# A change to a kernel

A Trainium2 kernel in Tile. Each change is traced through the code before it is run; then its result is given, and at the end why.

## The kernel

This version passes the check below. Parts that the changes do not touch are left out, as marked.

~~~python
# ... lines 1 to 4 stand in the diff
from concourse import mybir
from concourse.bass import ds
from concourse.masks import make_identity
from concourse._compat import with_exitstack
F32 = mybir.dt.float32
BF16 = mybir.dt.bfloat16
I32 = mybir.dt.int32
U32 = mybir.dt.uint32
AF = mybir.ActivationFunctionType
ALU = mybir.AluOpType
AX = mybir.AxisListType
PSUM = bass.MemoryType.PSUM
DRAM = bass.MemoryType.DRAM
P = 128
J = 17
BIG = 1.0e30
LN_EPS = 1e-5
SB = 4
NC = 4
BINS = P // NC
CH = 4
PIECE = 6
def bins_of_degrees(lam):
    return max(0, int(lam - 3.0 * lam ** 0.5))
# ... lines 29 to 44 stand in the diff
    tc: tile.TileContext,
    x: bass.AP,
    src: bass.AP,
    dst: bass.AP,
    etype: bass.AP,
    ntype: bass.AP,
    Wk: bass.AP,
    Wq: bass.AP,
    Wv: bass.AP,
    Wa: bass.AP,
    Watt: bass.AP,
    Wmsg: bass.AP,
    pri: bass.AP,
    skip: bass.AP,
    ln_g: bass.AP,
    ln_b: bass.AP,
    ff_w: bass.AP,
    ff_b: bass.AP,
    out: bass.AP,
):
    nc = tc.nc
    N, D = out.shape
    NP = x.shape[0]
    NT = NP // P
    EC = src.shape[1]
    NCH = EC // J
    L, TY, _, _ = Wk.shape
    _, H, RT, HS, _ = Watt.shape
    HP = H // 2
    TG = RT // 16
    TC = TY // NC
    LOW = bins_of_degrees(P * EC / N)
    CB, MB = len(OWN_SLOTS), len(MIXED_SLOTS)
    KB = list(OWN_SLOTS) * NC + list(MIXED_SLOTS)
    NB = len(KB)
    MIXED0 = NC * CB * P
    NR = NB * P
    TOP = NC * CB
# ... lines 83 to 87 left out
    assert KB[TOP] == OWN + RK * REST and RK * REST * H <= P and REST == 2
    PAD = P * EC + P
    STB0 = 4
    NEAR = 64
# ... lines 92 to 100 stand in the diff
    tabs = [dram.tile([NP * RT, 2 * D], F32, name=f"tab{l}") for l in range(L)]
    kvs = dram.tile([PAD, 1], I32, name="kvs")
    typed = dram.tile([NB, P], BF16, name="typed")
    hqx = dram.tile([NR, 3 * D], F32, name="hqx")
    hqd, xrd = hqx[:, :2 * D], hqx[:, 2 * D:]
    qrd = dram.tile([NR, D], F32, name="qrd")
    ident = keep.tile([P, P], F32, name="ident")
    make_identity(nc, ident)
# ... lines 109 to 117 left out
    row2 = keep.tile([P, TG, NB], I32, name="row2")
    alpha = keep.tile([P, L, NB], F32, name="alpha")
    beta = keep.tile([P, L, NB], F32, name="beta")
    over = keep.tile([1, 1], I32, name="over")
    deepest = keep.tile([1, 1], I32, name="deepest")
    tyr = keep.tile([NB, P], BF16, name="tyr")
# ... lines 124 to 131 stand in the diff
    gt = wts.tile([P, L, D], F32, name="gt")
    bt = wts.tile([P, L, D], F32, name="bt")
    ffw = wts.tile([P, D], F32, name="ffw")
    ffb = wts.tile([1, D], F32, name="ffb")
    one_row = wts.tile([1, P], F32, name="one_row")
# ... lines 137 to 151 stand in the diff
        first = nc.vector.tensor_scalar(prit, prit, 1.0 / float(HS) ** 0.5, None, op0=ALU.mult)
        nc.vector.tensor_tensor(bdk, bdk, prit.unsqueeze(2).to_broadcast([P, RT, 2 * HS]),
# ... lines 154 to 163 stand in the diff
            nc.sync.dma_start(bt[:, l], ln_b[l:l + 1, :].to_broadcast([P, D]))
        nc.sync.dma_start(ffw, ff_w)
        nc.sync.dma_start(ffb, ff_b.unsqueeze(0))
        nc.vector.memset(one_row, 1.0)
    def superblocks(n):
# ... lines 169 to 171 left out
    def superblocks_of_slots(many):
        def cuts(n, k):
# ... lines 174 to 177 left out
            for first in range(1, min(SB, n) + 1):
                for rest in cuts(n - first, k - 1):
                    yield (first, *rest)
# ... lines 181 to 185 left out
    def behind(what, other):
        tc.add_manual_dep(
# ... lines 188 to 190 left out
            reason="not wanted sooner")
    stream = {}
    class Held:
        def __init__(self, engine):
            self.engine = engine
        def __getattr__(self, name):
            issue = getattr(self.engine, name)
            def held(*args, **kwargs):
                put = issue(*args, **kwargs)
# ... lines 200 to 208 left out
    on = On()
    def rows(ap, i0, k):
# ... lines 211 to 218 left out
        for _ in linear_steps(pool, types, ntb, hT, n, outs):
            pass
    def linear_steps(pool, types, ntb, hT, n, outs):
        types = list(types)
        some = 2 if len(types) > TC else TC
        for t0 in range(0, len(types), some):
# ... lines 225 to 230 left out
            if t != types[-1]:
                yield
    def linear_of(pool, nps, types, ntb, hT, n, w):
        types = list(types)
        some, ps = 2 if len(types) > TC else TC, None
        for t0 in range(0, len(types), some):
            xms = list(masked(pool, types[t0:t0 + some], ntb, hT, n))
            yield
            if ps is None:
                ps = nps.tile([P, SB * P], F32, name="nb")
            for t, xm in xms:
                on.tensor.matmul(ps[:, :n], w[:, t, :], xm[:, :n],
                                 start=(t == types[0]), stop=(t == types[-1]))
            if t != types[-1]:
                yield
        return ps
    def transposed(nps, src_of, k):
        tr = nps.tile([P, SB * P], F32, name="nb")
# ... lines 249 to 258 stand in the diff
                        "p b (t c) -> p b t c", t=16)
                    for b in range(w):
                        s = slice((hp + b) * 2 * HS, (hp + b + 1) * 2 * HS)
                        stream[nc.tensor] = nc.tensor.matmul(
                            pt[:, b], yT[s, i * P:(i + 1) * P], bd[s, tt, :],
                            start=True, stop=True)
                    c0 = half * D + hp * 2 * HS
                    to = st[:, :, c0:c0 + w * 2 * HS].rearrange("p t (b c) -> p b t c", b=w)
                    if hp in share:
# ... lines 268 to 274 stand in the diff
    pp2 = prep.enter_context(tc.tile_pool(name="prep2", bufs=2))
    pps = prep.enter_context(tc.tile_pool(name="prep_ps", bufs=1, space=PSUM))
    dsti = pp.tile([P, EC], I32, name="dsti")
    srci = pp.tile([P, EC], I32, name="srci")
    eti = pp.tile([P, EC], I32, name="eti")
    kvi = pp.tile([P, EC], I32, name="kvi")
    nxt = pp.tile([P, 1], I32, name="nxt")
# ... lines 282 to 296 stand in the diff
    nodef = pp.tile([P, NT], F32, name="nodef")
    colf = pp.tile([P, P], F32, name="colf")
    rowf = pp.tile([P, 1], F32, name="rowf")
    nc.gpsimd.iota(colf, pattern=[[1, P]], base=0, channel_multiplier=0,
                   allow_small_or_imprecise_dtypes=True)
    nc.gpsimd.iota(rowf, pattern=[[0, 1]], base=0, channel_multiplier=1,
                   allow_small_or_imprecise_dtypes=True)
    nc.gpsimd.iota(nodef, pattern=[[P, NT]], base=0, channel_multiplier=1,
# ... lines 305 to 315 stand in the diff
             for j in range(BINS)]
    for j in range(BINS):
        if j == 0 or rooms[j] != rooms[j - 1]:
            nc.gpsimd.memset(caps[:, j:], float(rooms[j]))
# ... lines 320 to 325 left out
    wide = TY * NT
    half = wide // 2
    ntrf = pp.tile([NT, P], F32, name="ntrf")
    nc.vector.tensor_copy(ntrf, ntr)
    nt_ps = pps.tile([P, NT], F32, name="ps")
    nc.tensor.transpose(nt_ps, ntrf, ident[:NT, :NT])
    above = pp.tile([P, P], F32, name="above")
    nc.vector.tensor_scalar(above, colf, rowf, None, op0=ALU.is_gt)
    above_b = pp.tile([P, P], BF16, name="above_b")
    nc.vector.tensor_copy(above_b, above)
    upto_b = pp.tile([P, P], BF16, name="upto_b")
    nc.vector.tensor_scalar(upto_b, above, -1.0, None, op0=ALU.add)
    ones_b = pp.tile([P, P], BF16, name="ones_b")
# ... lines 339 to 350 stand in the diff
    nc.vector.tensor_copy(colb, colf)
    below = pp.tile([P, P], F32, name="below")
    nc.vector.tensor_scalar(below, colf, rowf, None, op0=ALU.is_lt)
    c_pss = [tnb.tile([P, SB * P], F32, name="tb") for _ in range(2)]
    b_pss = [tnb.tile([P, SB * P], F32, name="tb") for _ in range(2)]
    for m, pss in ((ones_b, c_pss), (upto_b, b_pss)):
# ... lines 357 to 374 stand in the diff
    placeb = pp.tile([P, NT], BF16, name="placeb")
# ... lines 376 to 402 stand in the diff
        old = spans(t - 1)[1] if t else spans(t)[0]
        n = spans(t)[1] - old
        xg = tp.tile([P, XB, D], F32, name="xg", bufs=2) if n else None
        for i in range(n):
            nc.gpsimd.indirect_dma_start(
                out=xg[:, i, :], out_offset=None, in_=x,
                in_offset=bass.IndirectOffsetOnAxis(ap=inv[:, old + i:old + i + 1], axis=0))
        fetched.append(xg)
    fetch(0)
    falls = pp.tile([P, EC], F32, name="falls", tag="lo")
    nc.vector.tensor_tensor(falls[:, :EC - 1], dsti[:, :EC - 1], dsti[:, 1:], op=ALU.is_gt)
    nc.vector.tensor_tensor(falls[:, EC - 1:], dsti[:, EC - 1:], nxt, op=ALU.is_gt)
    nfalls = pp.tile([P, 2], F32, name="nfalls")
    nc.vector.tensor_reduce(nfalls[:, 0:1], falls, axis=AX.X, op=ALU.add)
    lowest = pp.tile([P, 1], F32, name="lowest")
    nc.vector.tensor_copy(lowest, dsti[:, 0:1])
    nc.vector.tensor_scalar(nfalls[:, 1:2], dsti[:, EC - 1:], lowest, None, op0=ALU.subtract)
    nc.vector.tensor_scalar(nfalls[:, 1:2], nfalls[:, 1:2], float(NEAR), None, op0=ALU.is_ge)
    nc.vector.tensor_tensor(nfalls[:, 0:1], nfalls[:, 0:1], nfalls[:, 1:2], op=ALU.max)
    nf_ps = pps.tile([P, 1], F32, name="ps")
    nc.tensor.matmul(nf_ps, ones, nfalls[:, 0:1], start=True, stop=True)
    nc.vector.scalar_tensor_tensor(kvi, srci, float(RT), eti, op0=ALU.mult, op1=ALU.add)
    nfi = pp.tile([1, 1], I32, name="nfi")
# ... lines 426 to 440 stand in the diff
        nc.sync.dma_start(sk, skip[l:l + 1, :].to_broadcast([P, TY]))
        nc.scalar.activation(sk, sk, AF.Sigmoid)
        sks.append(sk)
    prep_order.close()
    shift_t = pp.tile([P, TY], I32, name="shift_t")
    odd = pp.tile([P, 1], F32, name="odd")
    is_row = pp.tile([P, 2], F32, name="is_row")
    def settled():
        nc.vector.tensor_tensor(first_t[:, 0], first_t[:, 0], base_t[:, 0], op=ALU.subtract)
        nc.vector.tensor_scalar(first_t[:, 1], first_t[:, 0], 0.0, None, op0=ALU.max)
        nc.vector.tensor_tensor(first_t[:, 1], first_t[:, 1], base_t[:, 1], op=ALU.min)
        nc.vector.tensor_copy(shift_t, first_t[:, 1])
# ... lines 453 to 458 stand in the diff
                                    op1=ALU.mult)
    def ordered(got, deg):
        tot_ps = pps.tile([P, NT], F32, name="ps")
        nc.tensor.matmul(tot_ps, ones, deg, start=True, stop=True)
# ... lines 463 to 465 left out
        pre_ps = pps.tile([P, NT], F32, name="ps")
        nc.tensor.matmul(pre_ps, above, deg, start=True, stop=True)
        ptr = pp.tile([P, NT], F32, name="ptr")
        yield
        nc.vector.tensor_tensor_scan(ptr, ones[:, :NT], tot, 0.0, op0=ALU.mult, op1=ALU.add)
        nc.vector.tensor_tensor(ptr, ptr, tot, op=ALU.subtract)
        nc.vector.tensor_tensor(ptr, ptr, pre_ps, op=ALU.add)
        got.append((deg, ptr))
        yield
    sorted_first = []
    def degrees_any(got):
        loi = pp.tile([P, EC], I32, name="loi", tag="lo")
        hii = pp.tile([P, EC], I32, name="hii", tag="srci")
        lob = pp.tile([P, EC], BF16, name="lob", tag="eti")
        hib = pp.tile([P, EC], BF16, name="hib", tag="onehot")
        nc.vector.tensor_single_scalar(loi, dsti, P - 1, op=ALU.bitwise_and)
        nc.vector.tensor_single_scalar(hii, dsti, 7, op=ALU.arith_shift_right)
        nc.vector.tensor_copy(lob, loi)
        nc.vector.tensor_copy(hib, hii)
# ... lines 485 to 492 stand in the diff
                                    colb[:, :NT].unsqueeze(1).to_broadcast([P, J, NT]),
                                    op=ALU.is_equal)
            for j in range(J):
                sorted_first.append(
                    nc.tensor.matmul(deg_ps, ol[:, j, :], oh[:, j, :], start=(c == 0 and j == 0),
                                     stop=(c == NCH - 1 and j == J - 1)))
        nc.vector.tensor_copy(deg_far, deg_ps)
        yield from ordered(got, deg_far)
    def degrees(got):
        rel = pp.tile([P, EC + NEAR], F32, name="rel", tag="lo")
        nc.vector.tensor_scalar(rel[:, :EC], dsti, lowest, None, op0=ALU.subtract)
        nc.vector.tensor_scalar(rel[:, EC:], colf[:, :NEAR], -1.0, float(NEAR - 1),
                                op0=ALU.mult, op1=ALU.add)
        nid = pp.tile([P, NEAR], I32, name="nid")
        nc.vector.tensor_scalar(nid, rel[:, EC:], lowest, None, op0=ALU.add)
        parts = pp.tile([P, 2, NEAR], I32, name="nidparts")
        nc.vector.tensor_single_scalar(parts[:, 0], nid, P - 1, op=ALU.bitwise_and)
        nc.vector.tensor_single_scalar(parts[:, 1], nid, 7, op=ALU.arith_shift_right)
        sums = pp.tile([P, EC], F32, name="sums", tag="eti")
        near, ends = sums[:, :NEAR], sums[:, NEAR:2 * NEAR + 1]
        at = sums[:, 3 * NEAR:5 * NEAR].rearrange("p (a c) -> p a c", a=2)
# ... lines 514 to 516 left out
        for c0 in range(0, NEAR, 8):
# ... lines 518 to 529 left out
        deg_ps = pps.tile([P, NT], F32, name="ps")
        counted = []
        def counts(c0):
            sl = slice(c0, c0 + SB)
            ol = pp2.tile([P, SB, P], BF16, name="ol", tag="oc")
# ... lines 535 to 537 left out
            oh = pp2.tile([P, SB, NT], BF16, name="oh", tag="rh", bufs=1)
# ... lines 539 to 547 left out
        def summed():
            c0, ol, ov = counted.pop(0)
# ... lines 550 to 553 left out
        for c0 in range(0, NEAR, SB):
# ... lines 555 to 568 left out
    with tc.If(unsorted > 0):
        found = []
        for _ in degrees_any(found):
# ... lines 572 to 576 left out
        with tc.For_i(0, EC, 1) as j:
# ... lines 578 to 582 left out
            c0 = pp.tile([P, 1], I32, name="c0")
            nc.gpsimd.indirect_dma_start(
                out=c0, out_offset=None, in_=cnt[:],
                in_offset=bass.IndirectOffsetOnAxis(ap=pair[:, 0:1], axis=0))
            dr_ps = pps.tile([P, P], F32, name="ps")
            nc.tensor.transpose(dr_ps, df.to_broadcast([P, P]), ident)
            same = pp.tile([P, P], F32, name="same")
# ... lines 590 to 595 left out
            nc.vector.tensor_reduce(n_prior, prior, axis=AX.X, op=ALU.add)
            c0f = pp.tile([P, 1], F32, name="c0f")
            nc.vector.tensor_copy(c0f, c0)
# ... lines 599 to 603 left out
            nc.vector.tensor_scalar(last, n_prior, 1.0, n_same, op0=ALU.add, op1=ALU.is_equal)
            spare = pp.tile([P, 1], F32, name="spare")
            nc.vector.tensor_scalar(spare, rowf, float(NP), None, op0=ALU.add)
# ... lines 607 to 609 left out
            nc.vector.tensor_tensor(to, df, spare, op=ALU.add)
            nc.gpsimd.indirect_dma_start(
                out=cnt[:], out_offset=bass.IndirectOffsetOnAxis(ap=to[:, 0:1], axis=0),
                in_=c1, in_offset=None)
# ... lines 614 to 620 stand in the diff
    nc.sync.dma_start(kvs[:P * EC, 0].rearrange("(p j) -> p j", p=P), kvi)
    nc.sync.dma_start(kvs[P * EC:, :], zrow)
    for r in range(N * RT, NP * RT, P):
        n = min(P, NP * RT - r)
        nc.sync.dma_start(tabs[1][r:r + n, :], zeros[:n])
    with tc.manual_schedule(engines={mybir.EngineType.Pool, *engines}):
        def rank_order():
            found = []
            yield from degrees(found)
            deg, ptr = found[0]
            real = pp.tile([P, NT], F32, name="real")
            nc.vector.tensor_scalar(real, nodef, float(N), None, op0=ALU.is_lt)
            nc.vector.tensor_tensor(deg, deg, real, op=ALU.mult)
            clsi = pp.tile([P, NT], I32, name="clsi")
            nc.vector.tensor_single_scalar(clsi, nti, TC.bit_length() - 1,
                                           op=ALU.arith_shift_right)
# ... lines 637 to 651 left out
            row_ps = pps.tile([P, P], F32, name="ps")
# ... lines 653 to 703 left out
            rank = pp.tile([P, NT], F32, name="rank")
# ... lines 705 to 709 left out
                c_ps = pps.tile([P, SB, P], F32, name="ps")
# ... lines 711 to 755 left out
            say_ps = pps.tile([P, 4, NB], F32, name="ps")
            told = []
            def tell():
                i0, k, ol, ov = told.pop(0)
# ... lines 760 to 762 left out
            for n, (i0, k) in enumerate(superblocks(NT)):
                sl = slice(i0, i0 + k)
                pool, tags = (pp, ("eti", "lo")) if n % 2 else (pp2, ("rl", "rv"))
                ol = pool.tile([P, SB, P], F32, name="ol", tag=tags[0], bufs=1)
# ... lines 767 to 769 left out
                oh = pp2.tile([P, SB, NB], F32, name="rh", bufs=1)
# ... lines 771 to 796 left out
            some = pp.tile([P, NB], I32, name="some")
            nc.vector.tensor_scalar(some, meta[:, 0], -1.0, float(NP - 1),
                                    op0=ALU.add, op1=ALU.min)
            ty_ps = pps.tile([NB, P], F32, name="ps")
# ... lines 801 to 806 left out
            beside = limits_of(meta, full, rest_at)
            stored = []
            for i0, k in superblocks(NB):
                for b in range(i0, i0 + k):
                    nc.gpsimd.indirect_dma_start(
                        out=ell[:, KO[b]:KO[b] + (OWN if b == TOP else KB[b])], out_offset=None,
                        in_=kvs[:],
                        in_offset=bass.IndirectOffsetOnAxis(ap=start[:, b:b + 1], axis=0))
# ... lines 815 to 822 left out
                for i in range(k):
                    nc.gpsimd.indirect_dma_start(
                        out=xr[:, i, :], out_offset=None, in_=x,
                        in_offset=bass.IndirectOffsetOnAxis(ap=some[:, i0 + i:i0 + i + 1], axis=0))
# ... lines 827 to 830 left out
                if i0 <= TOP < i0 + k:
                    for _ in beside:
                        pass
                    nc.gpsimd.indirect_dma_start(
                        out=ell[:, KO[TOP] + OWN:KO[TOP] + OWN + REST], out_offset=None, in_=kvs[:],
                        in_offset=bass.IndirectOffsetOnAxis(ap=rest_at[0][:, 0:1], axis=0))
            nc.sync.dma_start(*stored.pop())
            yield "done"
        def limits_of(meta, full, rest_at):
# ... lines 840 to 847 left out
            row_ps = pps.tile([P, 2], F32, name="ps")
# ... lines 849 to 865 left out
            of_ps = pps.tile([P, P + 2], F32, name="ps")
# ... lines 867 to 879 left out
            onehot = pp.tile([P, NB, TY], F32, name="onehot")
# ... lines 881 to 904 left out
            two_ps = pps.tile([2, P], F32, name="ps")
# ... lines 906 to 909 left out
            mt_ps = pps.tile([1, 2], F32, name="ps")
# ... lines 911 to 915 left out
        ranking = rank_order()
        held = {}
        def first0(got):
            n = spans(0)[1]
            assert HI[0] == 0 and HI[1] <= WIN == n * P
            xg = fetched.pop(0)
            hT, kT, vT = (tp.tile([P, w], F32, name=name)
# ... lines 923 to 925 left out
            for i0, k in ((0, 1), (1, n - 1)):
                sl = slice(i0 * P, (i0 + k) * P)
                tr = tnb.tile([P, SB * P], F32, name="tb")
                for i in range(k):
                    put = nc.tensor.transpose(tr[:, i * P:(i + 1) * P], xg[:, i0 + i, :], ident)
# ... lines 931 to 936 left out
                    ps = tnb.tile([P, SB * P], F32, name="tb")
# ... lines 938 to 944 left out
        def linears0(got, t):
            b0, b1, _ = spans(t)
            old = spans(t - 1)[1]
            n = b1 - old
            xg = fetched.pop(0)
# ... lines 950 to 953 left out
            hT, kT, vT = (tp.tile([P, w], F32, name=name)
                          for name, w in (("hT", WB * P), ("kT", WC), ("vT", WC)))
            if t + 1 < TY and HI[t + 1] - LO[t] > WIN:
                for yT in (kT, vT):
                    nc.gpsimd.memset(yT[:, WIN:HI[t + 1] - LO[t]], 0.0)
            was = spans(t - 1)[0] * P
            for to, of, end in ((hT, held[0], old * P), (kT, held[1], HI[t]),
                                (vT, held[2], HI[t])):
                nc.vector.tensor_copy(to[:, :end - LO[t]], of[:, LO[t] - was:end - was])
            yield
            for i0 in range(0, n, SB):
                k = min(SB, n - i0)
                tr = tnb.tile([P, SB * P], F32, name="tb")
                for i in range(k):
                    nc.tensor.transpose(tr[:, i * P:(i + 1) * P], xg[:, i0 + i, :], ident)
# ... lines 969 to 975 stand in the diff
                nc.tensor.matmul(ps, wkqv[:, i, t, :], hT[:, ds(at, WIN)], start=True, stop=True)
                yield
                if i:
                    nc.vector.tensor_copy(yT[:, ds(at, WIN)], ps)
                else:
                    nc.scalar.copy(yT[:, ds(at, WIN)], ps)
                yield
            held.clear()
# ... lines 984 to 1018 stand in the diff
            pass
    prep.close()
    def arm(fast):
# ... lines 1022 to 1031 left out
        nps = ctx2.enter_context(tc.tile_pool(name="nps", bufs=2 if fast else 5, space=PSUM))
        turn, held = [0], None
        if fast:
            hold_ps = ctx2.enter_context(tc.tile_pool(name="hold", bufs=1, space=PSUM))
            held = hold_ps.tile([P, 2, SB * P], F32, name="held")
# ... lines 1037 to 1062 left out
            by = npl.tile([NB, SB, P], BF16, name="by")
# ... lines 1064 to 1085 left out
        def queries0(got, i0, k, types):
# ... lines 1087 to 1092 left out
            hT = transposed(nps, lambda i: hr[:, i, :], k)
# ... lines 1094 to 1105 left out
        def edges(l):
# ... lines 1107 to 1145 left out
                ps = tps.tile([P, 2, SB * P], F32, name="tb")[:, 0, :n]
                nc.tensor.matmul(ps, by, what, start=True, stop=True)
                nc.scalar.copy(to, ps)
            def finished(s, i, chunks, kvt, a, sums, den):
                i0, k, _ = sbs[s]
                K = KB[i0 + i]
                av = a[:, :K, :]
                rest = None
                if i0 + i == TOP:
                    rest, chunks = kvt[-1], chunks[:-1]
# ... lines 1156 to 1177 left out
                on.vector.tensor_reduce(den[:, i, :], w.rearrange("p k h -> p h k"),
                                        axis=AX.X, op=ALU.add)
                acc = held[:, 0].rearrange("p (k c) -> p k c", k=CH)
                wide = acc.shape[1]
# ... lines 1182 to 1219 left out
                on.vector.tensor_reduce(sums[:, i, :], acc.rearrange("p k c -> p c k"),
                                        axis=AX.X, op=ALU.add)
# ... lines 1222 to 1253 left out
            for s, (i0, k, types) in enumerate(sbs):
# ... lines 1255 to 1260 left out
                for i in range(k):
# ... lines 1262 to 1270 left out
                    def step(end=False):
# ... lines 1272 to 1520 left out
                def store(tg, st, b=i0 + i):
                    late.append([8, (tg, st, b)])
# ... lines 1523 to 1535 left out
        def edges_any(l):
            with tc.tile_pool(name="sp", bufs=1) as sp:
# ... lines 1538 to 1548 left out
                left = sp.tile([P, NB], F32, name="left")
# ... lines 1550 to 1617 left out
                    def store(tg, st, b=i0 + i):
                        nc.sync.dma_start(
                            tabs[0].rearrange("(n g t) c -> g n (t c)", g=TG, t=16)[
                                tg, b * P:(b + 1) * P, :],
                            st.rearrange("p t c -> p (t c)"))
# ... lines 1623 to 1652 left out
def kernel(**inputs):
# ... lines 1654 to 1671 left out
    for name, a in given.items():
        arrays[f"in_{name}_dram"] = a
        args.append(nc.dram_tensor(f"in_{name}_dram", a.shape, mybir.dt.from_np(a.dtype),
                                   kind="ExternalInput").ap())
    args.append(nc.dram_tensor("out_0_dram", (n, d), F32, kind="ExternalOutput").ap())
# ... lines 1677 to 1680 left out
~~~

## The check

Each version is built for the chip and then run in the instruction-level simulator with its race detector on. The run must end, and the outputs must be finite and agree with the reference within bounds. A version can fail by a data race, a semaphore race, a deadlock, NaN or inf, wrong values, a read of memory that it has not written, or a refusal by the build. The simulator fills memory that was never written with NaN and refuses most reads of bytes that still belong to an earlier tile. Tile gives a tile its slot at its first write; tiles of one tag take their slots in the order in which the code first writes them, while other ready work may be reordered; a deadlock over slots is found when the kernel is built.

## Change 1, to the kernel above

~~~diff
--- before.py
+++ after.py
@@ -1,4 +1,3 @@
-import itertools
 from contextlib import ExitStack
 import concourse.bass as bass
 import concourse.tile as tile
@@ -29,16 +28,20 @@
 OWN_SLOTS = (25, 21, 19, 18, 17, 16, 15, 15, 14, 12, 11)
 MIXED_SLOTS = (42, 20, 16, 14, 9)
 OWN, REST = 26, 2
+AHEAD = 4
 def windows_of_types(n, pad, types, width):
     import math
+    gone = P * (1.0 - (1.0 - 1.0 / types) ** (n // P))
     low, high = [0], [0]
     for t in range(1, types):
         share = t / types
-        mean, dev = pad + n * share, math.sqrt(n * share * (1 - share))
+        mean = pad + n * share - gone * min(t, AHEAD)
+        dev = math.sqrt(n * share * (1 - share))
         low.append(max(0, int((mean - 5.0 * dev) // P) * P))
         high.append(int(mean + 5.0 * dev) + 1)
     assert n / types + pad + 5.0 * math.sqrt(n / types) <= width
-    return low, high
+    left = n + pad - AHEAD * (gone - 5.0 * math.sqrt(P / 4.0) / 2.0)
+    return low, high, -(-int(left) // P)
 @with_exitstack
 def kernel_body(
     ctx: ExitStack,
@@ -92,9 +95,11 @@
     assert D == P and H * HS == D and H == 8 and HS == 16 and EC % J == 0 and NP > N and L == 2
     assert max(KB) * H + P <= 512 and max(KB) <= P and min(KB) >= CH and NR >= NP and NB <= P and TY == NC * TC
     WIN = SB * P
-    LO, HI = windows_of_types(N, NP - N, TY, WIN)
+    LO, HI, NS = windows_of_types(N, NP - N, TY, WIN)
+    assert NS <= NT
     WC = max(HI[t] - LO[t] for t in range(TY)) + WIN
     WB = -(-WC // P)
+    assert AHEAD <= SB and AHEAD <= TY and WC >= SB * P
     keep = ctx.enter_context(tc.tile_pool(name="keep", bufs=1))
     wts = ctx.enter_context(tc.tile_pool(name="wts", bufs=1))
     dram = ctx.enter_context(tc.tile_pool(name="dram", bufs=1, space=DRAM))
@@ -124,8 +129,8 @@
     all_rows = keep.tile([NB, P], BF16, name="all_rows")
     nc.vector.memset(all_rows, 1.0)
     wkqv = wts.tile([P, 3, TY, D], F32, name="wkqv")
-    wq0 = wts.tile([P, TY, D], F32, name="wq0")
-    wa = wts.tile([P, TY, D], F32, name="wa")
+    wqa = wts.tile([P, 2, TY, D], F32, name="wqa")
+    wq0, wa = wqa[:, 0], wqa[:, 1]
     bdk = wts.tile([P, RT, 2 * HS], F32, name="bdk")
     bdv = wts.tile([P, RT, 2 * HS], F32, name="bdv")
     prit = wts.tile([P, RT], F32, name="prit")
@@ -137,15 +142,15 @@
     def load_typed(to, w):
         nc.scalar.dma_start(to, w.rearrange("t d o -> d t o"))
     def load_edge_weights(l):
+        assert l
         nc.vector.memset(bdk, 0.0)
         nc.vector.memset(bdv, 0.0)
         for h in range(H):
             s = slice(h * HS, (h + 1) * HS)
             c = slice((h % 2) * HS, (h % 2 + 1) * HS)
             nc.scalar.dma_start(bdk[s, :, c], Watt[l, h].rearrange("t d o -> d t o"))
-            (nc.scalar if l else nc.sync).dma_start(bdv[s, :, c],
-                                                    Wmsg[l, h].rearrange("t d o -> d t o"))
-        (nc.scalar if l else nc.sync).dma_start(
+            nc.scalar.dma_start(bdv[s, :, c], Wmsg[l, h].rearrange("t d o -> d t o"))
+        nc.scalar.dma_start(
             prit,
             pri[l].unsqueeze(1).to_broadcast([H, HS, RT]))
     def scale_edge_weights():
@@ -154,10 +159,17 @@
                                 op=ALU.mult)
         return first
     engines = (mybir.EngineType.PE, mybir.EngineType.Activation, mybir.EngineType.DVE)
+    made_of = wkqv[:, 2].rearrange("p t d -> p (t d)")
     def load_first():
-        load_typed(wkqv[:, 0], Wk[0])
-        load_typed(wkqv[:, 1], Wv[0])
-        load_edge_weights(0)
+        for t0, t1 in ((0, AHEAD), (AHEAD, TY)):
+            for i, w in enumerate((Wk, Wv)):
+                nc.scalar.dma_start(wkqv[:, i, t0:t1], w[0, t0:t1].rearrange("t d o -> d t o"))
+    def load_by_type():
+        for i, w in enumerate((Watt, Wmsg)):
+            nc.sync.dma_start(
+                made_of[i * RT:(i + 1) * RT].rearrange("t (h c) -> t h c", h=H),
+                w[0].rearrange("h t d e -> t h (d e)"))
+        nc.sync.dma_start(prit, pri[0].unsqueeze(1).to_broadcast([H, HS, RT]))
     def load_later():
         for l in range(L):
             nc.sync.dma_start(gt[:, l], ln_g[l:l + 1, :].to_broadcast([P, D]))
@@ -249,10 +261,10 @@
         for i in range(k):
             on.tensor.transpose(tr[:, i * P:(i + 1) * P], src_of(i), ident)
         return tr
-    def table_block(pool, ps_pool, kT, vT, i, share, bufs, store, w=1):
+    def table_block(pool, ps_pool, kT, vT, i, share, bufs, store, w=1, take=None, fine=False):
         for tg in range(TG):
             tt = slice(tg * 16, (tg + 1) * 16)
-            st = pool.tile([P, 16, 2 * D], F32, name="st", bufs=bufs)
+            st = take() if take else pool.tile([P, 16, 2 * D], F32, name="st", bufs=bufs)
             for half, (yT, bd) in enumerate(((kT, bdk), (vT, bdv))):
                 for hp in range(0, HP, w):
                     pt = ps_pool.tile([P, w, SB * P], F32, name="tb").rearrange(
@@ -268,7 +280,10 @@
                         nc.vector.tensor_copy(to, pt)
                     else:
                         stream[nc.scalar] = nc.scalar.copy(to, pt)
-                yield
+                    if fine:
+                        yield
+                if not fine:
+                    yield
             store(tg, st)
     prep = ctx.enter_context(ExitStack())
     pp = prep.enter_context(tc.tile_pool(name="prep", bufs=1))
@@ -282,15 +297,14 @@
     nti = pp.tile([P, NT], I32, name="nti")
     ntr = pp.tile([NT, P], I32, name="ntr")
     nc.sync.dma_start(ntr, ntype.rearrange("(i p) -> i p", p=P))
+    load_by_type()
     nc.sync.dma_start(dsti, dst[0:P])
     nc.sync.dma_start(nxt, dst[1:P + 1, 0:1])
     nc.sync.dma_start(srci, src)
     nc.sync.dma_start(eti, etype)
-    nc.sync.dma_start(wq0, Wq[0].rearrange("t d o -> d t o"))
-    nc.sync.dma_start(wa, Wa[0].rearrange("t d o -> d t o"))
     prep_order = ctx.enter_context(ExitStack())
     prep_order.enter_context(tc.manual_schedule(
-        engines={mybir.EngineType.DVE, mybir.EngineType.Pool}))
+        engines={mybir.EngineType.Pool, *engines}))
     load_first()
     coli = pp.tile([P, P], I32, name="coli")
     rowi = pp.tile([P, 1], I32, name="rowi")
@@ -305,11 +319,17 @@
                    allow_small_or_imprecise_dtypes=True)
     nc.gpsimd.iota(coli, pattern=[[1, P]], base=0, channel_multiplier=0)
     nc.gpsimd.iota(rowi, pattern=[[0, 1]], base=0, channel_multiplier=1)
+    toend = pp.tile([P, NT], F32, name="toend", tag="rank")
+    nc.gpsimd.iota(toend, pattern=[[-1, NT]], base=NT, channel_multiplier=0,
+                   allow_small_or_imprecise_dtypes=True)
+    rowend = pp.tile([P, 1], F32, name="rowend")
+    nc.gpsimd.iota(rowend, pattern=[[0, 1]], base=NT * P, channel_multiplier=1,
+                   allow_small_or_imprecise_dtypes=True)
     tp = prep.enter_context(tc.tile_pool(name="tp", bufs=2))
     tnb = prep.enter_context(tc.tile_pool(name="tnb", bufs=7, space=PSUM))
     base_t = pp.tile([P, 2, TY], F32, name="base_t")
     for t in range(TY):
-        nc.gpsimd.memset(base_t[:, 0, t:t + 1], float(LO[t]))
+        nc.gpsimd.memset(base_t[:, 0, t:t + 1], float(LO[t] + 1))
         nc.gpsimd.memset(base_t[:, 1, t:t + 1], float(HI[t] - LO[t]))
     caps = pp.tile([P, BINS], F32, name="caps")
     rooms = [P * sum(1 for k in OWN_SLOTS if j == BINS - 1 or k >= LOW + BINS - 1 - j)
@@ -339,12 +359,35 @@
     nc.vector.memset(ones_b, 1.0)
     ntf = pp.tile([P, NT], F32, name="ntf")
     nc.vector.tensor_copy(ntf, nt_ps)
-    ty1 = tp.tile([P, TY, NT], BF16, name="ty1", tag="st", bufs=STB0)
+    sort_w = tp.tile([P, 4 * P, SB * P // 32], BF16, name="sort_w", tag="st", bufs=STB0).rearrange(
+        "p a b -> p (a b)")
+    ty1 = sort_w[:, :wide].rearrange("p (t i) -> p t i", t=TY)
     nc.vector.tensor_tensor(ty1, ntf.unsqueeze(1).to_broadcast([P, TY, NT]),
                             colf[:, :TY].unsqueeze(2).to_broadcast([P, TY, NT]), op=ALU.is_equal)
-    ty1f = ty1.rearrange("p t i -> p (t i)")
-    sums_t = tp.tile([P, 4, wide], F32, name="sums_t", tag="st", bufs=STB0)
+    ty1f = sort_w[:, :wide]
+    toward = pp.tile([P, AHEAD, NT], F32, name="toward", tag="onehot")
+    nc.vector.tensor_tensor(toward, ty1[:, :AHEAD],
+                            toend.unsqueeze(1).to_broadcast([P, AHEAD, NT]), op=ALU.mult)
+    firstmost = pp.tile([P, AHEAD], F32, name="firstmost")
+    nc.vector.tensor_reduce(firstmost, toward, axis=AX.X, op=ALU.max)
+    ahead_f = pp.tile([P, AHEAD], F32, name="ahead_f")
+    nc.vector.tensor_scalar(ahead_f, firstmost, -float(P), rowend, op0=ALU.mult, op1=ALU.add)
+    ahead = pp.tile([P, AHEAD], I32, name="ahead")
+    nc.vector.tensor_scalar(ahead, ahead_f, float(NP - 1), None, op0=ALU.min)
+    xa = tp.tile([P, SB, D], F32, name="xg", bufs=2)
+    for e in range(AHEAD):
+        nc.gpsimd.indirect_dma_start(
+            out=xa[:, e, :], out_offset=None, in_=x,
+            in_offset=bass.IndirectOffsetOnAxis(ap=ahead[:, e:e + 1], axis=0))
+    nc.vector.tensor_tensor(toward, toward, firstmost.unsqueeze(2).to_broadcast([P, AHEAD, NT]),
+                            op=ALU.not_equal)
+    nc.vector.tensor_tensor(ty1[:, :AHEAD], ty1[:, :AHEAD], toward, op=ALU.mult)
+    sums_t = tp.tile([P, 4, SB * P * 2], F32, name="sums_t", tag="st", bufs=STB0)[:, :, :wide]
     cnt_t, run_t, at_t, got_t = (sums_t[:, i] for i in range(4))
+    ahead_rows = pp.tile([P, TG, AHEAD], I32, name="ahead_rows")
+    for tg in range(TG):
+        nc.vector.tensor_scalar(ahead_rows[:, tg], ahead_f, float(TG), float(tg),
+                                op0=ALU.mult, op1=ALU.add)
     ones = pp.tile([P, P], F32, name="ones")
     nc.vector.memset(ones, 1.0)
     colb = pp.tile([P, P], BF16, name="colb")
@@ -357,18 +400,94 @@
         for h, ps in enumerate(pss):
             nc.tensor.matmul(ps[:, :half], m, ty1f[:, h * half:(h + 1) * half],
                              start=True, stop=True)
+    by_e = []
+    for i in range(2):
+        ps = tnb.tile([P, SB * P], F32, name="tb")
+        for e in range(HS):
+            nc.tensor.transpose(
+                ps[:, e * RT:(e + 1) * RT],
+                made_of[i * RT:(i + 1) * RT].rearrange("t (c e) -> t c e", e=HS)[:, :, e],
+                ident[i * RT:(i + 1) * RT, i * RT:(i + 1) * RT])
+        by_e.append(ps[:, :HS * RT].rearrange("p (e t) -> p t e", e=HS))
+    pair_i = pp.tile([P, 1], I32, name="pair_i")
+    pair_of = pp.tile([P, 2], F32, name="pair_of")
+    takes = []
+    def take():
+        takes.append(takes.pop(0))
+        return takes[-1]
+    tables0 = []
+    def put0(st, rows_of_piece):
+        put = nc.gpsimd.indirect_dma_start(
+            out=tabs[0].rearrange("(n t) c -> n (t c)", t=16),
+            out_offset=bass.IndirectOffsetOnAxis(ap=rows_of_piece, axis=0),
+            in_=st.rearrange("p t c -> p (t c)"), in_offset=None,
+            bounds_check=NP * TG - 1, oob_is_err=False)
+        for other in tables0:
+            tc.declare_no_dep(put.ins, other.ins, reason="rows of other nodes")
+        tables0.append(put)
+    def ahead_linears(hT, kT, vT, e0, e1):
+        sl = slice(e0 * P, e1 * P)
+        tr = tnb.tile([P, SB * P], F32, name="tb")
+        for e in range(e0, e1):
+            nc.tensor.transpose(tr[:, (e - e0) * P:(e - e0 + 1) * P], xa[:, e, :], ident)
+        nc.scalar.copy(hT[:, sl], tr[:, :(e1 - e0) * P])
+        yield
+        for i, yT in enumerate((kT, vT)):
+            ps = tnb.tile([P, SB * P], F32, name="tb")
+            for e in range(e0, e1):
+                nc.tensor.matmul(ps[:, (e - e0) * P:(e - e0 + 1) * P], wkqv[:, i, e, :],
+                                 hT[:, e * P:(e + 1) * P], start=True, stop=True)
+            nc.scalar.copy(yT[:, sl], ps[:, :(e1 - e0) * P])
+            yield
+    def ahead_steps():
+        hT, kT, vT = (tp.tile([P, w], F32, name=name)
+                      for name, w in (("hT", WB * P), ("kT", WC), ("vT", WC)))
+        yield from ahead_linears(hT, kT, vT, 0, 1)
+        rest = ahead_linears(hT, kT, vT, 1, AHEAD)
+        for e in range(AHEAD):
+            def store(tg, st, e=e):
+                put0(st, ahead_rows[:, tg, e:e + 1])
+            for n, _ in enumerate(table_block(tp, tnb, kT, vT, e, (), STB0, store,
+                                              take=take, fine=True)):
+                if e == 0 and n >= HP:
+                    next(rest, None)
+                yield
+            for _ in rest:
+                pass
+    ahead_work = ahead_steps()
+    def beside_sort(n=1):
+        for _ in range(n):
+            next(ahead_work, None)
+    for i in range(2):
+        takes.append(tp.tile([P, 16, 2 * D], F32, name="st", bufs=STB0))
+    takes.append(wqa.rearrange("p a t d -> p (a t d)").rearrange("p (t c) -> p t c", t=16))
     nc.vector.tensor_copy(cnt_t[:, :half], c_pss[0][:, :half])
     nc.vector.tensor_copy(cnt_t[:, half:], c_pss[1][:, :half])
-    nc.vector.tensor_tensor_scan(run_t, ones[:, 0:1].to_broadcast([P, wide]), cnt_t, 0.0,
+    nc.vector.tensor_tensor_scan(run_t, ones[:, 0:1].to_broadcast([P, wide]), cnt_t, 1.0,
                                  op0=ALU.mult, op1=ALU.add)
     for h in range(2):
         nc.vector.tensor_tensor(at_t[:, h * half:(h + 1) * half],
                                 run_t[:, h * half:(h + 1) * half], b_pss[h][:, :half], op=ALU.add)
     nc.vector.tensor_tensor(got_t, at_t, ty1f, op=ALU.mult)
+    nc.vector.tensor_single_scalar(pair_i, rowi, HS.bit_length() - 1, op=ALU.arith_shift_right)
+    nc.vector.tensor_single_scalar(pair_i, pair_i, 1, op=ALU.bitwise_and)
+    nc.vector.tensor_copy(pair_of[:, 1:2], pair_i)
+    nc.vector.tensor_scalar(pair_of[:, 0:1], pair_of[:, 1:2], -1.0, 1.0, op0=ALU.mult, op1=ALU.add)
+    nc.vector.tensor_scalar(prit, prit, 1.0 / float(HS) ** 0.5, None, op0=ALU.mult)
+    for a in range(2):
+        nc.vector.scalar_tensor_tensor(
+            bdk[:, :, a * HS:(a + 1) * HS], by_e[0], pair_of[:, a:a + 1],
+            prit.unsqueeze(2).to_broadcast([P, RT, HS]), op0=ALU.mult, op1=ALU.mult)
+    beside_sort(2)
+    for a in range(2):
+        nc.vector.tensor_scalar(bdv[:, :, a * HS:(a + 1) * HS], by_e[1], pair_of[:, a:a + 1], None,
+                                op0=ALU.mult)
+        beside_sort(2)
     place = pp.tile([P, NT], F32, name="place")
     nc.vector.tensor_reduce(place, got_t.rearrange("p (t i) -> p i t", t=TY), axis=AX.X, op=ALU.add)
+    beside_sort(2)
     placei = pp.tile([P, NT], I32, name="placei")
-    nc.vector.tensor_copy(placei, place)
+    nc.vector.tensor_scalar(placei, place, -1.0, None, op0=ALU.add)
     placep = pp.tile([P, 2, NT], I32, name="placep")
     nc.vector.tensor_single_scalar(placep[:, 1], placei, 7, op=ALU.arith_shift_right)
     nc.vector.tensor_single_scalar(placep[:, 0], placei, P - 1, op=ALU.bitwise_and)
@@ -376,27 +495,43 @@
     nc.vector.tensor_copy(placeb, placep[:, 1])
     placef = pp.tile([P, NT], F32, name="placef")
     nc.vector.tensor_copy(placef, placep[:, 0])
-    row1 = tp.tile([P, NT, P], BF16, name="row1", tag="st", bufs=STB0)
-    col1 = tp.tile([P, NT, 2, NT], BF16, name="col1", tag="st", bufs=STB0)
-    inv_ps = pps.tile([P, 2, NT], F32, name="ps")
-    for i0 in range(0, NT, 17):
-        sl = slice(i0, min(i0 + 17, NT))
+    nowhere = 2 ** (NT - 1).bit_length()
+    assert nowhere * P >= NP
+    cold = pp.tile([P, NT], BF16, name="cold")
+    nc.vector.tensor_scalar(cold, colf[:, :NT], -float(nowhere), None, op0=ALU.add)
+    inv_ps = pps.tile([P, 2, NS], F32, name="ps")
+    step, at0 = 16, wide
+    for c0, i0 in enumerate(range(0, NT, step)):
+        sl = slice(i0, min(i0 + step, NT))
         k = sl.stop - sl.start
-        nc.vector.tensor_tensor(col1[:, sl, 1], placeb[:, sl].unsqueeze(2).to_broadcast([P, k, NT]),
-                                colb[:, :NT].unsqueeze(1).to_broadcast([P, k, NT]), op=ALU.is_equal)
-        nc.vector.tensor_tensor(col1[:, sl, 0], col1[:, sl, 1],
-                                colb[:, sl].unsqueeze(2).to_broadcast([P, k, NT]), op=ALU.mult)
-        nc.vector.tensor_scalar(col1[:, sl, 1], col1[:, sl, 1], rowf, None, op0=ALU.mult)
+        at1 = at0 + (c0 % 2) * step * (P + 2 * NS)
+        at2 = at1 + step * P
+        row1 = sort_w[:, at1:at2].rearrange("p (i c) -> p i c", i=step)
+        col1 = sort_w[:, at2:at2 + step * 2 * NS].rearrange("p (i a c) -> p i a c", i=step, a=2)
+        nc.vector.tensor_tensor(col1[:, :k, 1], placeb[:, sl].unsqueeze(2).to_broadcast([P, k, NS]),
+                                colb[:, :NS].unsqueeze(1).to_broadcast([P, k, NS]), op=ALU.is_equal)
+        beside_sort(2)
+        nc.vector.tensor_tensor(col1[:, :k, 0], col1[:, :k, 1],
+                                cold[:, sl].unsqueeze(2).to_broadcast([P, k, NS]), op=ALU.mult)
+        beside_sort(2)
+        nc.vector.tensor_scalar(col1[:, :k, 1], col1[:, :k, 1], rowf, None, op0=ALU.mult)
         for i in range(sl.start, sl.stop):
-            nc.vector.tensor_scalar(row1[:, i], colb, placef[:, i:i + 1], None, op0=ALU.is_equal)
-            nc.tensor.matmul(inv_ps, row1[:, i], col1[:, i], start=(i == 0), stop=(i == NT - 1))
-    inv2 = pp.tile([P, 2, NT], F32, name="inv2")
-    nc.vector.tensor_copy(inv2, inv_ps)
-    inv = pp.tile([P, NT], I32, name="inv")
-    nc.vector.scalar_tensor_tensor(inv, inv2[:, 0], float(P), inv2[:, 1], op0=ALU.mult, op1=ALU.add)
+            nc.vector.tensor_scalar(row1[:, i - i0], colb, placef[:, i:i + 1], None,
+                                    op0=ALU.is_equal)
+            nc.tensor.matmul(inv_ps, row1[:, i - i0], col1[:, i - i0], start=(i == 0),
+                             stop=(i == NT - 1))
+            if i % 4 == 3:
+                beside_sort()
+    inv2 = pp.tile([P, NS], F32, name="inv2")
+    nc.vector.tensor_scalar(inv2, inv_ps[:, 0], float(P), float(nowhere * P),
+                            op0=ALU.mult, op1=ALU.add)
+    place2 = pp.tile([P, NS], F32, name="place2", tag="inv")
+    nc.vector.tensor_tensor(place2, inv2, inv_ps[:, 1], op=ALU.add)
+    inv = pp.tile([P, NS], I32, name="inv_get", tag="placei")
+    nc.vector.tensor_scalar(inv, place2, float(NP - 1), None, op0=ALU.min)
     def spans(t):
-        end = min(-(-(HI[t] + WIN) // P), NT)
-        return LO[t] // P, end, (LO[t + 1] if t + 1 < TY else NT * P) // P
+        end = min(-(-(HI[t] + WIN) // P), NS)
+        return LO[t] // P, end, (LO[t + 1] if t + 1 < TY else NS * P) // P
     XB = max(spans(t)[1] - (spans(t - 1)[1] if t else spans(t)[0]) for t in range(TY))
     fetched = []
     def fetch(t):
@@ -426,15 +561,21 @@
     nc.vector.tensor_copy(nfi, nf_ps[0:1, :])
     far = pp.tile([P, 1], F32, name="far")
     nc.vector.tensor_scalar(far, nf_ps, 1.0, None, op0=ALU.min)
-    rows1 = pp.tile([P, TG, NT], I32, name="rows1")
+    rows1 = pp.tile([P, TG, NS], I32, name="rows1")
     for tg in range(TG):
-        nc.vector.tensor_scalar(rows1[:, tg], inv, float(TG), float(tg), op0=ALU.mult, op1=ALU.add)
+        nc.vector.tensor_scalar(rows1[:, tg], place2, float(TG), float(tg),
+                                op0=ALU.mult, op1=ALU.add)
+    beside_sort(4)
     first_t = pp.tile([P, 2, TY], F32, name="first_t")
     odd_t = pp.tile([P, 2, TY], F32, name="odd_t")
     runs, cnts = (of.rearrange("p (t i) -> p t i", t=TY) for of in (run_t, cnt_t))
     nc.vector.tensor_tensor(first_t[:, 0], runs[:, :, 0], cnts[:, :, 0], op=ALU.subtract)
     nc.vector.tensor_tensor(odd_t[:, 1], runs[:, :, NT - 1], first_t[:, 0], op=ALU.subtract)
-    scale_edge_weights()
+    many_left = pp.tile([P, 1], F32, name="many_left")
+    nc.vector.tensor_scalar(many_left, runs[:, TY - 1, NT - 1:], float(NS * P + 1), None,
+                            op0=ALU.is_gt)
+    while len(tables0) < 4 and next(ahead_work, ahead_work) is not ahead_work:
+        pass
     sks = []
     for l in range(L):
         sk = pp2.tile([P, TY], F32, name="sk")
@@ -453,6 +594,7 @@
         nc.vector.tensor_tensor(odd_t[:, 0], first_t[:, 0], first_t[:, 1], op=ALU.not_equal)
         nc.vector.tensor_scalar(odd_t[:, 1], odd_t[:, 1], float(WIN), None, op0=ALU.is_gt)
         nc.vector.tensor_reduce(odd, odd_t.rearrange("p a t -> p (a t)"), axis=AX.X, op=ALU.max)
+        nc.vector.tensor_tensor(odd, odd, many_left, op=ALU.max)
         nc.vector.tensor_copy(nti, ntf)
         for i in range(2):
             nc.vector.tensor_scalar(is_row[:, i:i + 1], rowf, float(i), -1.0, op0=ALU.is_equal,
@@ -485,8 +627,9 @@
         deg_ps = pps.tile([P, NT], F32, name="ps")
         for c in range(NCH):
             cols = slice(c * J, (c + 1) * J)
-            ol = tp.tile([P, J, P], BF16, name="ol", tag="st", bufs=STB0)
-            oh = tp.tile([P, J, NT], BF16, name="oh", tag="st", bufs=STB0)
+            o0 = (c % 2) * J * (P + NT)
+            ol = sort_w[:, o0:o0 + J * P].rearrange("p (j c) -> p j c", j=J)
+            oh = sort_w[:, o0 + J * P:o0 + J * (P + NT)].rearrange("p (j c) -> p j c", j=J)
             nc.vector.tensor_tensor(ol, lob[:, cols].unsqueeze(2).to_broadcast([P, J, P]),
                                     colb.unsqueeze(1).to_broadcast([P, J, P]), op=ALU.is_equal)
             nc.vector.tensor_tensor(oh, hib[:, cols].unsqueeze(2).to_broadcast([P, J, NT]),
@@ -614,7 +757,7 @@
             nc.gpsimd.indirect_dma_start(
                 out=order[:], out_offset=bass.IndirectOffsetOnAxis(ap=pos[:, 0:1], axis=0),
                 in_=pair, in_offset=None)
-        both = tp.tile([P, EC, 2], I32, name="both", tag="st", bufs=STB0)
+        both = sort_w[:, :4 * EC].bitcast(I32).rearrange("p (j c) -> p j c", c=2)
         nc.sync.dma_start(both, order.rearrange("(p j) c -> p j c", p=P))
         nc.vector.tensor_copy(dsti, both[:, :, 0])
         nc.vector.tensor_copy(kvi, both[:, :, 1])
@@ -969,7 +1112,7 @@
                 c0 = (old - b0 + i0) * P
                 nc.scalar.copy(hT[:, c0:c0 + k * P], tr[:, :k * P])
                 yield
-            if b1 == NT and (b1 - b0) * P < HI[t] - LO[t] + WIN:
+            if b1 == NS and (b1 - b0) * P < HI[t] - LO[t] + WIN:
                 nc.vector.memset(hT[:, (b1 - b0) * P:], 0.0)
             for i, yT in enumerate((kT, vT)):
                 ps = tnb.tile([P, SB * P], F32, name="tb")
@@ -984,35 +1127,30 @@
             held.update(enumerate((hT, kT, vT)))
             got.append((kT, vT))
         load_later()
-        tables0 = []
-        def put0(st, tg, b):
-            put = nc.gpsimd.indirect_dma_start(
-                out=tabs[0].rearrange("(n t) c -> n (t c)", t=16),
-                out_offset=bass.IndirectOffsetOnAxis(ap=rows1[:, tg, b:b + 1], axis=0),
-                in_=st.rearrange("p t c -> p (t c)"), in_offset=None,
-                bounds_check=NP * TG - 1, oob_is_err=False)
-            for other in tables0:
-                tc.declare_no_dep(put.ins, other.ins, reason="rows of other nodes")
-            tables0.append(put)
         got, stage = [], ""
         fetch(1)
         first = first0(got)
-        next(first)
+        for n, _ in enumerate(ahead_work):
+            if n % HP == HP - 1:
+                stage = next(ranking, "done")
+            if n >= 5 * HP and n % HP == 0:
+                next(first)
+        for _ in first:
+            pass
+        nc.sync.dma_start(wq0, Wq[0].rearrange("t d o -> d t o"))
+        nc.sync.dma_start(wa, Wa[0].rearrange("t d o -> d t o"))
         for t in range(TY):
             b0, _, b1 = spans(t)
             beside = linears0(got, t + 1) if t + 1 < TY else iter(())
-            if not t:
-                beside = itertools.chain(first, beside)
             if t + 2 < TY:
                 fetch(t + 2)
             for b in range(b0, b1):
                 def store(tg, st, b=b):
-                    put0(st, tg, b)
-                share = (1, 3) if b == 0 or stage in ("gathers", "done") else ()
+                    put0(st, rows1[:, tg, b:b + 1])
+                share = (1, 3) if stage in ("gathers", "done") else ()
                 for half, _ in enumerate(table_block(tp, tnb, *got[t], b - b0, share, STB0, store)):
                     next(beside, None)
-                    if b:
-                        stage = next(ranking, "done")
+                    stage = next(ranking, "done")
             for _ in beside:
                 pass
         for _ in ranking:
~~~

### Trace

1. The hunks, in order.
- The `itertools` import is removed.
- `AHEAD = 4` is added. `windows_of_types` shifts LO/HI by `gone` and returns NS.
- New asserts on NS, AHEAD and WC.
- `wq0` and `wa` become halves of one tile, `wqa`.
- `load_edge_weights` asserts `l`.
- `made_of` aliases `wkqv[:, 2]`. `load_first` is split by type, and `load_by_type` is new.
- `table_block` gains `take` and `fine`.
- The early `wq0`/`wa` loads are removed, and `manual_schedule` now covers PE, ACT, DVE and Pool.
- `toend`, `rowend` and `base_t` +1.
- `sort_w` (tag "st"), `toward`, `ahead`, `xa` (tag "xg"), a padded `sums_t`, `ahead_rows`.
- `by_e` transposes (tag "tb"), `takes`, `put0` moved up, `ahead_steps`, scan seed 1.0, `bdk`/`bdv` built on DVE.
- `row1`/`col1` inside `sort_w`, `inv_ps` [P,2,NS], `place2`, `inv`.
- `rows1` from `place2`, `many_left`, a drain to 4 stores.
- `odd` takes `many_left`.
- `ol`, `oh` and `both` move into `sort_w`.
- NT becomes NS in `linears0`.
- A new drive loop, and the `wq0`/`wa` loads move after it.

2. Sizes. `wqa` is viewed as `(p (t c), t=16)` and stands in for `st` [P,16,256]. So 2·TY·128 = 4096 and TY = 16. `made_of` has 2048 columns, and `t (h c)` with H=8 gives c = 256 = HS·HS, which fits. `ps[:, e*RT:(e+1)*RT]` with 16 values of e in 512 columns needs RT ≤ 32. With RT = 32, TG = 2, and the second transpose starts at partition 32 for both data and `ident`. HP = 4. The slot tables give NB = 49, so NT ≤ 49. The values of N and EC are left out.

3. Does `sort_w` hold its views? It has 512·16 = 8192 bf16 = 16 KiB, equal to `st` (16·256·4 B). `sums_t` is 4·1024·4 = 16 KiB. With NT ≤ 49, wide ≤ 784. The second `row1`/`col1` buffer ends at wide + 32·(128+2·NS) ≤ 784 + 7232 = 8016, under 8192. `ol`/`oh` end at 34·177 = 6018. `both` needs EC ≤ 2048. The old `both` was 8·EC bytes in the same tag, so its size is unchanged, and every view fits if EC is within 2048.

4. Tag "st" has 4 slots. They go to `sort_w`, `sums_t`, `takes[0]` and `takes[1]`, which fills the tag. The old users inside the `If` now use `sort_w`, so they take no slot. The main `table_block` allocates from "st" only after `for n, _ in enumerate(ahead_work)` has ended. By then `sums_t` has had its last read (`many_left`), `sort_w` its last in the `If`, and both takes their last stores. One doubt remains. `rank_order` advances during that loop, and the pool and tag of `xr` are left out.

5. Tag "tb" has 7 banks: `c_pss` 2, `b_pss` 2, `by_e` 2, six in all. The first `beside_sort(2)` takes `tr` as the seventh, then `ps` for k; the second takes `ps` for v. The DVE reads of `c_pss` and `b_pss` come earlier in code and wait on no ahead work, so those banks free. `by_e[1]` is read in the `bdv` loop. Until then at most `by_e[1]` and a few short-lived tiles are live. No cycle over banks forms.

6. When is `bdv` first read? Yields of `ahead_steps`: three from `ahead_linears(0,1)`, then one per hp. Calls 1–2 give yields 1–2. After a=0, calls 3–4 give the v linear and k-half hp 0, which reads `bdk`, already written for both a. After a=1 come hp 1 and hp 2. After `place` come hp 3 and yield 8, the first v-half matmul. Both `bdv` halves are written by then.

7. Values of `bdk`. Transpose e reads column c·16+e for c = h·16+d, so `ps[(h d), e·RT+t]` = Watt[h,t,d,e]. `pair_of[:,1]` = (p>>4)&1 = h%2 and `pair_of[:,0]` = 1 − that. Column block a is kept where h%2 = a and is zero elsewhere, which is the old layout. `prit` is scaled once. Each instruction takes one PSUM tensor input. The reload of `wkqv[:, 2]` is left out. It would be a later write on the same tile, which Tile orders.

8. `rest`. In block e=0, n runs 0..15, and `n >= HP` advances `rest` from n=4. Its three steps fill columns 128..512 of hT, kT and vT before e=1 reads them. WC ≥ 512 is asserted.

9. The `takes` rotation. Eight pieces use t0, t1, wqa, t0, t1, wqa, t0, t1. Each `put0` reads the tile, and the next copy into it is a write after read that Tile tracks. `wq0`/`wa` are loaded after the loop. Their readers, `queries0` for `wq0` and `nodes` for `wa`, lie in `arm`, later.

10. Ahead nodes. `toward` = onehot·(NT−i). Its maximum marks the first tile with type e in partition p. `ahead_f` = (NT−firstmost)·128 + p, which is that node. With no match, it equals NT·128+p ≥ NP. The gather is clamped to NP−1, and the rows ≥ NP·TG fall to `bounds_check`. With firstmost = 0, the mask zeroes entries that are already zero. Different types give different nodes, so `declare_no_dep` holds.

11. Sort offsets. The seed 1.0 raises `run_t` by 1, `placei` subtracts 1, and `base_t` adds 1 against `first_t`. `odd_t[:,1]` is a difference, so it is unaffected. A removed node has place 0 and placei −1. Then −1>>7 = −1 matches no column, so its `col1` is zero. For a filled place, (i−64)·128 + 64·128 + p is the node. `cold` = i−64 is exact in bf16. An empty place gives nowhere·128 ≥ NP. It is clamped for the gather and dropped in the scatter.

12. Tags on `pp`. `inv` takes tag "placei" after `placep` has read `placei`. `toward` ("onehot") and `toend` ("rank") die before `hib`, `onehot` and `rank`. `place2` dies at `rows1`. `xa` holds one "xg" slot and `fetch(0)` holds the other. `fetch(1)` waits for `xa`, whose last reads come at n=4 of block 0, long before.

13. The count of `next(first)`. Four stores are done when the while loop ends. The fourth store runs in the call that also emits yield 1 of block e=2. That leaves 15 + 16 = 31 yields, n = 0..30. `next(first)` fires at n = 20, 24 and 28 and has no default. `first0` has two groups of a transpose and two linears. Its yields are left out, so three cannot be confirmed. Its hT/kT/vT take the second slot of each tag. `linears0(1)` needs the ahead slots, which are free after the loop.

14. The removed `if b` guard. Ranking now starts at n=3, after the `If`, and `degrees` needs nothing from the tables. About 24 yields are spent by `beside_sort` before the drain, which is fewer than the 35 needed for four stores. A half-filled take therefore stays live across the `If`, untouched inside it.

15. Windows. For NT near 47, gone ≈ 128·0.95 ≈ 122 per type. NS allows for 4·(122−14) removed against about 487 expected. `many_left` sends an excess to the fallback through `odd`. SBUF growth is small: a few KiB at most, with `cold`, `ahead_rows` and the index tiles. The total cannot be formed.

16. Weighing. No printed line shows a certain fault. The open points are the yields of `first0`, the tag of `xr` and the SBUF total, all of which would show at build time. The riskiest new access is the v-half matmul reading `bdv`. It is closed by both `tensor_scalar(bdv[:, :, a * HS:...` writes preceding yield 8. The forecast is a pass.

Verdict before the run: it passes the check (chance of passing: 66 in 100).

### Result

The version passed the check. It also gave the right result on a Trainium2 chip.

## Why change 1 passed

A near version deadlocked:

~~~text
DeadlockException: Deadlock detected!
Tile ol_667 (needed by I-657, BassTileConditionalBlock from kernel.py::714) is waiting for a slot of tag 'st' of pool 'tp' (bufs=4); only 1 of that tag's slots is held (by st_296), but this control-flow block can't start until as many are free as its body uses.
If the tiles on a line above must be live at the same time, raise bufs= for their tag or give some of them another tag.
  line 1815, in kernel: with tile.TileContext(nc) as tc:
~~~

From that version to this one:

~~~diff
--- before.py
+++ after.py
@@ -1,3 +1,2 @@
-import itertools
 from contextlib import ExitStack
 import concourse.bass as bass
@@ -173,6 +172,4 @@
         nc.sync.dma_start(prit, pri[0].unsqueeze(1).to_broadcast([H, HS, RT]))
     def load_later():
-        nc.sync.dma_start(wq0, Wq[0].rearrange("t d o -> d t o"))
-        nc.sync.dma_start(wa, Wa[0].rearrange("t d o -> d t o"))
         for l in range(L):
             nc.sync.dma_start(gt[:, l], ln_g[l:l + 1, :].to_broadcast([P, D]))
@@ -631,6 +628,7 @@
         for c in range(NCH):
             cols = slice(c * J, (c + 1) * J)
-            ol = tp.tile([P, J, P], BF16, name="ol", tag="st", bufs=STB0)
-            oh = tp.tile([P, J, NT], BF16, name="oh", tag="st", bufs=STB0)
+            o0 = (c % 2) * J * (P + NT)
+            ol = sort_w[:, o0:o0 + J * P].rearrange("p (j c) -> p j c", j=J)
+            oh = sort_w[:, o0 + J * P:o0 + J * (P + NT)].rearrange("p (j c) -> p j c", j=J)
             nc.vector.tensor_tensor(ol, lob[:, cols].unsqueeze(2).to_broadcast([P, J, P]),
                                     colb.unsqueeze(1).to_broadcast([P, J, P]), op=ALU.is_equal)
@@ -760,5 +758,5 @@
                 out=order[:], out_offset=bass.IndirectOffsetOnAxis(ap=pos[:, 0:1], axis=0),
                 in_=pair, in_offset=None)
-        both = tp.tile([P, EC, 2], I32, name="both", tag="st", bufs=STB0)
+        both = sort_w[:, :4 * EC].bitcast(I32).rearrange("p (j c) -> p j c", c=2)
         nc.sync.dma_start(both, order.rearrange("(p j) c -> p j c", p=P))
         nc.vector.tensor_copy(dsti, both[:, :, 0])
@@ -1136,11 +1134,13 @@
             if n % HP == HP - 1:
                 stage = next(ranking, "done")
-            if n == 5 * HP:
+            if n >= 5 * HP and n % HP == 0:
                 next(first)
+        for _ in first:
+            pass
+        nc.sync.dma_start(wq0, Wq[0].rearrange("t d o -> d t o"))
+        nc.sync.dma_start(wa, Wa[0].rearrange("t d o -> d t o"))
         for t in range(TY):
             b0, _, b1 = spans(t)
             beside = linears0(got, t + 1) if t + 1 < TY else iter(())
-            if not t:
-                beside = itertools.chain(first, beside)
             if t + 2 < TY:
                 fetch(t + 2)
~~~

The tightest place is tag "st" of pool `tp`, four slots (`STB0 = 4`). `sort_w`, `sums_t` and the two `takes.append(tp.tile([P, 16, 2 * D], F32, name="st", bufs=STB0))` tiles share it. A take stays live across `with tc.If(unsorted > 0)`, because `ahead_work` is drained only to `len(tables0) < 4` before that block and finishes after it.

The deciding rule comes from the message: a control-flow block cannot start until as many slots of a tag are free as its body uses. A tile whose later uses must run after the block cannot give its slot back, so a body that needs that slot never starts.

In the near version `ol`, `oh` and `both` inside the `If` were still tiles with `tag="st", bufs=STB0`. The message names `ol_667` waiting while `st_296` holds one slot, likely one of the `takes`. Three free slots were too few. Tile found this while building, so no program existed.

This version makes them views: `ol = sort_w[:, o0:o0 + J * P]...`, likewise `oh`, and `both = sort_w[:, :4 * EC].bitcast(I32)...`. The printed body then allocates nothing from "st". The original kernel had those same tile lines, but its table `st` tiles were first written only after the `If`. The pass and the chip run agree; whether either took the `unsorted > 0` branch is not shown.

The trace in hindsight. The forecast was right. Step 4 decided it: "The old users inside the `If` now use `sort_w`, so they take no slot." Step 14 added that a take stays live across the `If`.

Step 14 is false in "the 35 needed for four stores": the fourth store needs call 36, after 3 + 16 + 16 yields. Its "About 24" is too low: the count is 8 + 12 + 11 + 4 = 35 for 47 tiles, 36 for 48, and 8 + 16 + 12 + 4 = 40 for 49. NT is not printed, so "fewer" is not established. Step 13's 31 remaining yields hold only up to 48 tiles; with 49, 27 of the 67 remain and `next(first)` fires only at n = 20 and 24. A take stays live across the `If` in each case.

The pass shows that `first0` yields often enough, that the tag of `xr` does no harm and that SBUF suffices. Steps 2, 4, 7, 13 and 15 rested on left-out lines or inferred sizes; RT = 32 was assumed.

To carry over. When a change keeps a tile of some tag live across a `tc.If`, list every tile of that tag allocated inside the body and compare the body's need with the slots left free; views of a tile that is already held take no slot.
